# Raw-engine kernel for one adaLN block: twelve softmax-free attention layers folded into a per-batch matrix, then a top-2 gated expert FFN with hand-written semaphores

A Trainium2 kernel in raw Bass, reviewed for correctness before it was run.

## The reference

~~~python
import numpy as np
import jax
import jax.numpy as jnp
def _softmax(x, axis=-1):
    return jax.nn.softmax(x, axis=axis)
def _gelu(x):
    return jax.nn.gelu(x, approximate=True)
def _silu(x):
    return jax.nn.silu(x)
def _sigmoid(x):
    return jax.nn.sigmoid(x)
def _layernorm(x, axis=-1, eps=1e-05):
    m = jnp.mean(x, axis=axis, keepdims=True)
    v = jnp.var(x, axis=axis, keepdims=True)
    return (x - m) / jnp.sqrt(v + eps)
def _scatter_add(tgt, idx, src, axis=0):
    return tgt.at[idx].add(src)
def _segment_sum(src, seg, n):
    return jax.ops.segment_sum(src, seg, n)
kernel_name = 'mk_adaln_d1_jaxref_r8_0240f4'
def setup_inputs(seed: int=0):
    np.random.seed(seed)
    _w = jnp.asarray
    def _L0_attn_setup():
        import jax, jax.numpy as jnp
        import numpy as np
        N_LAYER = 12
        N_HEAD = 16
        N_EMBD = 128
        key = jax.random.key(seed)
        k0, k1, k2 = jax.random.split(key, 3)
        B, T, C = (4, 256, N_EMBD)
        inputs_embeds = jax.random.normal(k0, (B, T, C), dtype=jnp.float32)
        Wqkv = jax.random.normal(k1, (N_LAYER, 3 * C, C), dtype=jnp.float32) * 0.0002
        bqkv = jnp.zeros((N_LAYER, 3 * C), dtype=jnp.float32)
        Wproj = jax.random.normal(k2, (N_LAYER, C, C), dtype=jnp.float32) * 0.0002
        bproj = jnp.zeros((N_LAYER, C), dtype=jnp.float32)
        return {'inputs_embeds': inputs_embeds, 'Wqkv': Wqkv, 'bqkv': bqkv, 'Wproj': Wproj, 'bproj': bproj}
    _L0_attn_in = _L0_attn_setup()
    def _L0_ffn_setup():
        import jax, jax.numpy as jnp
        import numpy as np
        TOP_K = 2
        EPS = 1e-09
        key = jax.random.key(seed)
        ks = jax.random.split(key, 6)
        B, T, D, H, E = (4, 256, 128, 256, 8)
        x = jax.random.normal(ks[0], (B, T, D), dtype=jnp.float32)
        Wg = jax.random.normal(ks[1], (E, D), dtype=jnp.float32) * 0.02
        W1 = jax.random.normal(ks[2], (E, 2 * H, D), dtype=jnp.float32) * 0.02
        b1 = jax.random.normal(ks[3], (E, 2 * H), dtype=jnp.float32) * 0.02
        Wo = jax.random.normal(ks[4], (D, H), dtype=jnp.float32) * 0.02
        bo = jax.random.normal(ks[5], (D,), dtype=jnp.float32) * 0.02
        return {'x': x, 'Wg': Wg, 'W1': W1, 'b1': b1, 'Wo': Wo, 'bo': bo}
    _L0_ffn_in = _L0_ffn_setup()
    _L0_c = _w((lambda *s: np.random.randn(*s).astype(np.float32) * 0.05)(8, 128))
    _L0_wmod = _w((lambda *s: np.random.randn(*s).astype(np.float32) * 0.05)(128, 6 * 128) * 128 ** (-0.5))
    _d = {'L0_attn_inputs_embeds': _L0_attn_in['inputs_embeds'], 'L0_attn_Wqkv': _L0_attn_in['Wqkv'], 'L0_attn_bqkv': _L0_attn_in['bqkv'], 'L0_attn_Wproj': _L0_attn_in['Wproj'], 'L0_attn_bproj': _L0_attn_in['bproj'], 'L0_ffn_Wg': _L0_ffn_in['Wg'], 'L0_ffn_W1': _L0_ffn_in['W1'], 'L0_ffn_b1': _L0_ffn_in['b1'], 'L0_ffn_Wo': _L0_ffn_in['Wo'], 'L0_ffn_bo': _L0_ffn_in['bo'], 'L0_c': _L0_c, 'L0_wmod': _L0_wmod}
    _x0 = _d['L0_attn_inputs_embeds']
    _d['L0_attn_inputs_embeds'] = jax.random.normal(jax.random.fold_in(jax.random.key(seed), 1), (8, 256, 128), dtype=_x0.dtype)
    del _x0
    return _d
def reference(L0_attn_inputs_embeds, L0_attn_Wqkv, L0_attn_bqkv, L0_attn_Wproj, L0_attn_bproj, L0_ffn_Wg, L0_ffn_W1, L0_ffn_b1, L0_ffn_Wo, L0_ffn_bo, L0_c, L0_wmod):
    def _L0_attn_ref(inputs_embeds, Wqkv, bqkv, Wproj, bproj):
        import jax, jax.numpy as jnp
        import numpy as np
        N_LAYER = 12
        N_HEAD = 16
        N_EMBD = 128
        B, T, C = inputs_embeds.shape
        H = N_HEAD
        D = C // H
        scale = 1.0 / np.sqrt(D).astype(np.float32)
        x = inputs_embeds
        for i in range(N_LAYER):
            qkv = x @ Wqkv[i].T + bqkv[i]
            q, k, v = jnp.split(qkv, 3, axis=-1)
            q = q.reshape(B, T, H, D).transpose(0, 2, 1, 3)
            k = k.reshape(B, T, H, D).transpose(0, 2, 1, 3)
            v = v.reshape(B, T, H, D).transpose(0, 2, 1, 3)
            att = jnp.einsum('bhqd,bhkd->bhqk', q, k) * scale
            y = jnp.einsum('bhqk,bhkd->bhqd', att, v)
            y = y.transpose(0, 2, 1, 3).reshape(B, T, C)
            x = y @ Wproj[i].T + bproj[i] + x
        return x
    def _L0_ffn_ref(x, Wg, W1, b1, Wo, bo):
        import jax, jax.numpy as jnp
        import numpy as np
        TOP_K = 2
        EPS = 1e-09
        E = Wg.shape[0]
        gate_logits = jnp.einsum('btd,ed->bte', x, Wg)
        gate_scores = jax.nn.softmax(gate_logits, axis=-1)
        topk_val, topk_idx = jax.lax.top_k(gate_scores, TOP_K)
        topk_val = topk_val / (topk_val.sum(axis=-1, keepdims=True) + EPS)
        comb = (jax.nn.one_hot(topk_idx, E, dtype=x.dtype) * topk_val[..., None]).sum(axis=-2)
        out = jnp.zeros_like(x)
        for e in range(E):
            h = jnp.einsum('btd,hd->bth', x, W1[e]) + b1[e]
            a, b = jnp.split(h, 2, axis=-1)
            g = a * jax.nn.sigmoid(b)
            eo = jnp.einsum('bth,dh->btd', g, Wo) + bo
            out = out + eo * comb[..., e:e + 1]
        return out
    x = L0_attn_inputs_embeds
    mod = (_silu(L0_c) @ L0_wmod).reshape(L0_c.shape[0], 6, 1, -1)
    sa, ca, ga, sb, cb, gb = (mod[:, 0], mod[:, 1], mod[:, 2], mod[:, 3], mod[:, 4], mod[:, 5])
    ga = (2 * (ga >= 0) - 1) * jnp.maximum(jnp.abs(ga), 0.25)
    gb = (2 * (gb >= 0) - 1) * jnp.maximum(jnp.abs(gb), 0.25)
    h = _layernorm(x, axis=-1) * (1 + ca) + sa
    x = x + ga * _L0_attn_ref(h, L0_attn_Wqkv, L0_attn_bqkv, L0_attn_Wproj, L0_attn_bproj)
    h = _layernorm(x, axis=-1) * (1 + cb) + sb
    x = x + gb * _L0_ffn_ref(h, L0_ffn_Wg, L0_ffn_W1, L0_ffn_b1, L0_ffn_Wo, L0_ffn_bo)
    return x
_drawn_inputs = setup_inputs
def setup_inputs(seed=0):
    import zlib
    import numpy as np
    out = dict(_drawn_inputs(seed))
    spreads = {'L0_attn_bqkv': (0.0, 0.8), 'L0_attn_bproj': (0.0, 0.1)}
    factors = {'L0_attn_Wqkv': 8.0,
     'L0_attn_Wproj': 8.0,
     'L0_ffn_Wg': 8.0,
     'L0_ffn_W1': 8.0,
     'L0_ffn_b1': 23.559,
     'L0_ffn_Wo': 8.0,
     'L0_ffn_bo': 26.937}
    for name, (base, spread) in spreads.items():
        noise = np.random.default_rng([zlib.crc32(name.encode()), seed]).standard_normal(out[name].shape)
        drawn = base * np.exp(spread * noise) if base else spread * noise
        out[name] = jnp.asarray(drawn.astype(out[name].dtype))
    for name, factor in factors.items():
        out[name] = (out[name] * factor).astype(out[name].dtype)
    return out
~~~

## The kernel

A first version; none has passed the check yet.

The kernel writes the attention stream as `h = w T`, with `w = layernorm(x) + 1` and one 128×128 matrix per batch. Each of the twelve layers then updates only that matrix, through a Gram matrix computed once. The kv, q, t and hidden products, which would need slow fp32 matmuls, use an F32R high/low split in three passes. The second half normalises again, routes tokens to the top two of eight experts, and pipelines sigmoid, gating, accumulation and output projection over five engines in 512-token chunks.

~~~python
from contextlib import ExitStack
import numpy as np
import concourse.bass as bass
from concourse import mybir
P = 128
ALU = mybir.AluOpType
ACT = mybir.ActivationFunctionType
AX = mybir.AxisListType
F32 = mybir.dt.float32
F32R = mybir.dt.float32r
LN_EPS = 1e-5
TOPK_EPS = 1e-9
N_HEAD = 16
MIN_GATE = 0.25
def adaln_attention_moe(nc, x, w_layer, b_kv, wg_t, w1_t, b1_t, wo_t, bo_row, c_t, wmod, consts, sel, out):
    NTOK, C = x.shape
    L = w_layer.shape[0]
    E = wg_t.shape[1]
    H1 = w1_t.shape[2]
    HID = H1 // 2
    NJ = HID // P
    B = c_t.shape[1]
    NT = NTOK // P
    TPB = NT // B
    NP = B // 2
    TPP = 2 * TPB
    CH = TPP * P
    assert C == P and CH == 512 and NJ == 2 and L % 2 == 0 and L > 2
    with ExitStack() as ctx:
        def sb(name, shape, dt=F32):
            return ctx.enter_context(nc.sbuf_tensor(name, shape, dt))
        def sem(name):
            return ctx.enter_context(nc.semaphore(name))
        def f32(ap):
            return ap.bitcast(F32)
        bank = ctx.enter_context(nc.psum_tensor("bank", [P, NP, 512], F32))
        half = ctx.enter_context(nc.psum_tensor("half", [P, NP, 512], F32))
        spread_banks, out_bank, back_bank = half[:, 0:2], half[:, 2, :], half[:, 3, :]
        const_sb = sb("const_sb", [P, 3 * P + E])
        ident, center, head_mask = (const_sb[:, i * P:(i + 1) * P] for i in range(3))
        sel_raw = sb("sel_raw", [2 * E, E * P])
        sel_r = sb("sel_r", [2 * E, E, P], F32R)
        neg_half = sb("neg_half", [P, 4])
        rank = const_sb[:, 3 * P:3 * P + E]
        x_sb = sb("x_sb", [P, NT, P])
        c_sb = sb("c_sb", [P, B])
        wmod_sb = sb("wmod_sb", [P, 6 * P])
        wg_sb = sb("wg_sb", [P, E])
        w1_sb = sb("w1_sb", [P, E, H1])
        w1_hi = sb("w1_hi", [P, E, H1], F32R)
        w1_lo = sb("w1_lo", [P, E, H1], F32R)
        b1_sb = sb("b1_sb", [P, E, H1 // P])
        wo_sb = sb("wo_sb", [P, NJ, P])
        bo_sb = sb("bo_sb", [2 * E, P])
        WCOLS = 4 * P
        w_raw = sb("w_raw", [P, 2, WCOLS + 2])
        bkv_raw = sb("bkv_raw", [P, 2, 2 * P])
        w_hi = sb("w_hi", [P, 2, WCOLS], F32R)
        w_lo = sb("w_lo", [P, 2, WCOLS], F32R)
        bkv = sb("bkv", [P, 2, 2 * P])
        inv_c = sb("inv_c", [P, 2])
        b_mean = sb("b_mean", [P, 2, 2])
        sig_c = sb("sig_c", [P, B])
        silu_c = sb("silu_c", [P, B])
        mod = sb("mod", [P, 6, B])
        one_ca, one_cb, sa_mean = sb("one_ca", [P, B]), sb("one_cb", [P, B]), sb("sa_mean", [P, B])
        sign2, negated, size2 = sb("sign2", [P, 2, B]), sb("negated", [P, 2, B]), sb("size2", [P, 2, B])
        gates = sb("gates", [P, 2, B])
        stats = sb("stats", [P, NT, 6])
        mean_var = sb("mean_var", [P, NT, 2])
        var_eps = sb("var_eps", [P, NT])
        rstd = sb("rstd", [P, NT])
        z = sb("z", [P, NT, P])
        w = sb("w", [P, NT, P])
        w_t = sb("w_t", [P, NT, P])
        gram = sb("gram", [P, B, P])
        t_first = sb("t_first", [P, B, P])
        t_whole = t_first[:].rearrange("p (q b) c -> p q (b c)", b=2)
        t_hi = sb("t_hi", [P, NP, 2 * P], F32R)
        t_lo = sb("t_lo", [P, NP, 2 * P], F32R)
        kv = sb("kv", [P, NP, 2, 2 * P])
        q_t = sb("q_t", [P, NP, 2 * P])
        gv = sb("gv", [P, NP, 2 * P])
        m_heads = sb("m_heads", [P, NP, 2 * P])
        s_hi = sb("s_hi", [P, NP, 2 * P], F32R)
        s_lo = sb("s_lo", [P, NP, 2 * P], F32R)
        tg_t = sb("tg_t", [P, B, P])
        tg = gram
        x1 = sb("x1", [P, NT, P])
        h_t = sb("h_t", [P, NTOK])
        h_hi = sb("h_hi", [P, NTOK], F32R)
        h_lo = sb("h_lo", [P, NTOK], F32R)
        score = sb("score", [P, NT, E])
        work = sb("work", [P, 8, NT, E])
        small = sb("small", [P, 10, NT])
        comb = sb("comb", [P, NT, 2 * E])
        comb_r = sb("comb_r", [P, NT, E], F32R)
        comb_t = sb("comb_t", [2 * E, NTOK], F32R)
        kv_flat = kv[:].rearrange("p q b n -> p (q b n)")
        x_flat = x_sb[:].rearrange("p t c -> p (t c)")
        sig = kv_flat[:, 0:2 * CH].rearrange("p (s c) -> p s c", s=2)
        ff_t = kv_flat[:, 2 * CH:3 * CH]
        g = x_flat[:, 0:NJ * CH].rearrange("p (j c) -> p j c", j=NJ)
        acc = x_flat[:, NJ * CH:2 * NJ * CH].rearrange("p (j c) -> p j c", j=NJ)
        gm = [m[:].rearrange("p t c -> p (t c)")[:, k * CH * NJ:(k + 1) * CH * NJ]
              .rearrange("p (j c) -> p j c", j=NJ) for m in (w, w_t) for k in range(2)]
        names = """w_in bkv_in const_in w_ready out_ready out_stored consts_built w_split mv_done eps_done
            rstd_done t_ready w1_in w1_round w1_ready mv2_done eps2_done rstd2_done gm_ready wo_done
            acc_step wmod_in silu_done mod_mm w_done wt_mm mod_copied gram_mm t_made wt_copied
            gram_copied kv_done q_done kv_ready q_ready gv_done gv_ready m_done m_ready s_done s_ready
            t_done t_grown tg_t_ready tg_mm tg_ready attn_mm small_in z2_done h_mm h_ready logit_mm sig_ready b_done
            g_ready a_done cb_done ff_ready back_done h_hi_ready h_split comb_split comb_copied comb_mm
            sel_ready c_in silu_sig z_done t_hi_ready s_hi_ready gates_ready gate_dve gate_exp stats_done
            gate_step x1_ready stats2_done logit_copied""".split()
        S = {n: sem(n) for n in names}
        block = ctx.enter_context(nc.Block())
        def first_chunk(n):
            return isinstance(n, int) and n == 0
        def chunk(n, size):
            return slice(n * size, (n + 1) * size) if isinstance(n, int) else bass.ds(n * size, size)
        def count(layer, p):
            return layer * NP + (p + 1)
        x_in = [sem(f"x_in{p}") for p in range(NP)]
        @block.sync
        def _(sp):
            def load_x(p):
                sp.dma_start(x_sb[:, p * TPP:(p + 1) * TPP, :],
                             x[p * CH:(p + 1) * CH].rearrange("(t p) c -> p t c", p=P)).then_inc(x_in[p], 16)
            def load_layer(layer, slot):
                sp.dma_start(w_raw[:, slot, :], w_layer[layer]).then_inc(S["w_in"], 16)
                sp.dma_start(bkv_raw[:, slot, :], b_kv[layer].partition_broadcast(P)).then_inc(S["bkv_in"], 16)
            load_x(0)
            sp.dma_start(const_sb[:], consts).then_inc(S["const_in"], 16)
            load_layer(0, 0)
            for p in range(1, NP):
                load_x(p)
            sp.wait_ge(S["w_in"], 16)
            sp.wait_ge(S["bkv_in"], 16)
            load_layer(1, 1)
            with sp.Fori(0, L // 2 - 1) as i:
                for slot in range(2):
                    prepared = sp.snap(i * 2 + (slot + 1))
                    landed = sp.snap(i * 32 + 16 * (slot + 2))
                    sp.wait_ge(S["const_in"], 16)
                    sp.wait_ge(S["w_ready"], prepared)
                    sp.wait_ge(S["w_in"], landed)
                    sp.wait_ge(S["bkv_in"], landed)
                    load_layer(i * 2 + (slot + 2), slot)
            out_v = out.rearrange("(n t p) c -> n p t c", t=TPP, p=P)
            for n in range(NP):
                sp.wait_ge(S["out_ready"], n + 1)
                sp.dma_start(out_v[n], x1[:, n * TPP:(n + 1) * TPP, :]).then_inc(S["out_stored"], 16)
            sp.wait_ge(S["out_stored"], 16 * NP)
        @block.gpsimd
        def _(pool):
            nc.gpsimd.memset(neg_half[:], -0.5)
            nc.gpsimd.memset(inv_c[:], 1.0 / P).then_inc(S["consts_built"], 1)
            pool.wait_ge(S["consts_built"], 1)
            def make_rstd(p, mv_sem, eps_sem, rstd_sem):
                tiles = slice(p * TPP, (p + 1) * TPP)
                pool.wait_ge(S[mv_sem], (p + 1) * TPP)
                nc.gpsimd.tensor_scalar(var_eps[:, tiles], mean_var[:, tiles, 1], LN_EPS, None,
                                        ALU.add).then_inc(S[eps_sem], 1)
                pool.wait_ge(S[eps_sem], p + 1)
                nc.gpsimd.tensor_tensor(rstd[:, tiles], var_eps[:, tiles], neg_half[:, 0:TPP],
                                        ALU.pow).then_inc(S[rstd_sem], 1)
            def prepare(layer, slot):
                pool.wait_ge(S["w_in"], layer * 16 + 16)
                pool.wait_ge(S["bkv_in"], layer * 16 + 16)
                nc.gpsimd.tensor_tensor(b_mean[:, slot, :], w_raw[:, slot, WCOLS:WCOLS + 2], inv_c[:], ALU.mult)
                nc.gpsimd.tensor_scalar(bkv[:, slot, :], bkv_raw[:, slot, :], 1.0 / P, None, ALU.mult)
                nc.gpsimd.tensor_copy(w_hi[:, slot, :], w_raw[:, slot, 0:WCOLS]).then_inc(S["w_split"], 1)
                pool.wait_ge(S["w_split"], layer + 1)
                nc.gpsimd.tensor_tensor(w_lo[:, slot, :], w_raw[:, slot, 0:WCOLS], f32(w_hi[:, slot, :]),
                                        ALU.subtract).then_inc(S["w_ready"], 1)
            make_rstd(0, "mv_done", "eps_done", "rstd_done")
            prepare(0, 0)
            for p in range(1, NP):
                make_rstd(p, "mv_done", "eps_done", "rstd_done")
            prepare(1, 1)
            with pool.Fori(0, L // 2 - 1) as i:
                for slot in range(2):
                    pool.wait_ge(S["t_ready"], (i * 2 + (slot + 2)) * NP)
                    prepare(i * 2 + (slot + 2), slot)
            pool.wait_ge(S["w1_in"], 16)
            for e in range(E):
                nc.gpsimd.tensor_copy(w1_hi[:, e, :], w1_sb[:, e, :]).then_inc(S["w1_round"], 1)
                pool.wait_ge(S["w1_round"], e + 1)
                nc.gpsimd.tensor_tensor(w1_lo[:, e, :], w1_sb[:, e, :], f32(w1_hi[:, e, :]),
                                        ALU.subtract).then_inc(S["w1_ready"], 1)
            for p in range(NP):
                make_rstd(p, "mv2_done", "eps2_done", "rstd2_done")
            def add_expert(n, e):
                pool.wait_ge(S["gm_ready"], n * E + (e + 1))
                if e == 1:
                    if not first_chunk(n):
                        pool.wait_ge(S["wo_done"], n)
                    nc.gpsimd.tensor_tensor(acc, gm[0], gm[1], ALU.add).then_inc(S["acc_step"], 1)
                else:
                    pool.wait_ge(S["acc_step"], n * (E - 1) + (e - 1))
                    nc.gpsimd.tensor_tensor(acc, acc, gm[e % 4], ALU.add).then_inc(S["acc_step"], 1)
            for e in range(1, 3):
                add_expert(0, e)
            with pool.Fori(0, NP - 1) as i:
                for e in range(3, E):
                    add_expert(i, e)
                for e in range(1, 3):
                    add_expert(i + 1, e)
            for e in range(3, E):
                add_expert(NP - 1, e)
        @block.tensor
        def _(pe):
            def split_mm(dst, a_hi, a_lo, b_hi, b_lo):
                nc.tensor.matmul(dst, a_hi, b_hi, start=True, stop=False)
                nc.tensor.matmul(dst, a_hi, b_lo, start=False, stop=False)
                return nc.tensor.matmul(dst, a_lo, b_hi, start=False, stop=True)
            pe.wait_ge(S["wmod_in"], 16)
            pe.wait_ge(S["silu_done"], 1)
            for j in range(6):
                last = nc.tensor.matmul(half[:, 0, j * B:(j + 1) * B], wmod_sb[:, j * P:(j + 1) * P], silu_c[:],
                                        start=True, stop=True)
            last.then_inc(S["mod_mm"], 1)
            pe.wait_ge(S["const_in"], 16)
            for p in range(NP):
                pe.wait_ge(S["w_done"], p + 1)
                for t in range(TPP):
                    last = nc.tensor.transpose(bank[:, p, t * P:(t + 1) * P], w[:, p * TPP + t, :], ident)
                last.then_inc(S["wt_mm"], 1)
                if p == 0:
                    pe.wait_ge(S["mod_copied"], 1)
                for b in range(2):
                    for t in range(TPB):
                        tile = w[:, p * TPP + b * TPB + t, :]
                        last = nc.tensor.matmul(half[:, p, b * P:(b + 1) * P], tile, tile,
                                                start=(t == 0), stop=(t == TPB - 1))
                last.then_inc(S["gram_mm"], 1)
            def layer_products(layer, slot, first=False):
                wq, wkv, wp = slice(0, P), slice(P, 3 * P), slice(3 * P, 4 * P)
                pe.wait_ge(S["w_ready"], layer + 1)
                for p in range(NP):
                    pe.wait_ge(S["t_ready"], count(layer, p))
                    if first:
                        pe.wait_ge(S["wt_copied"], p + 1)
                        pe.wait_ge(S["gram_copied"], p + 1)
                    for b in range(2):
                        tb = slice(b * P, (b + 1) * P)
                        last = split_mm(bank[:, p, b * 2 * P:(b + 1) * 2 * P], t_hi[:, p, tb], t_lo[:, p, tb],
                                        w_hi[:, slot, wkv], w_lo[:, slot, wkv])
                    last.then_inc(S["kv_done"], 1)
                    split_mm(half[:, p, 0:2 * P], w_hi[:, slot, wq], w_lo[:, slot, wq],
                             t_hi[:, p, :], t_lo[:, p, :]).then_inc(S["q_done"], 1)
                for p in range(NP):
                    pe.wait_ge(S["kv_ready"], count(layer, p))
                    pe.wait_ge(S["q_ready"], count(layer, p))
                    for b in range(2):
                        last = nc.tensor.matmul(half[:, p, (2 + b) * P:(3 + b) * P], gram[:, 2 * p + b, :],
                                                kv[:, p, b, P:2 * P], start=True, stop=True)
                    last.then_inc(S["gv_done"], 1)
                for p in range(NP):
                    pe.wait_ge(S["gv_ready"], count(layer, p))
                    for b in range(2):
                        last = nc.tensor.matmul(bank[:, p, b * P:(b + 1) * P], kv[:, p, b, 0:P],
                                                gv[:, p, b * P:(b + 1) * P], start=True, stop=True)
                    last.then_inc(S["m_done"], 1)
                for p in range(NP):
                    pe.wait_ge(S["m_ready"], count(layer, p))
                    for b in range(2):
                        tb = slice(b * P, (b + 1) * P)
                        last = nc.tensor.matmul(bank[:, p, (2 + b) * P:(3 + b) * P], m_heads[:, p, tb],
                                                q_t[:, p, tb], start=True, stop=True)
                    last.then_inc(S["s_done"], 1)
                for p in range(NP):
                    pe.wait_ge(S["s_ready"], count(layer, p))
                    split_mm(half[:, p, 0:2 * P], w_hi[:, slot, wp], w_lo[:, slot, wp],
                             s_hi[:, p, :], s_lo[:, p, :]).then_inc(S["t_done"], 1)
            layer_products(0, 0, first=True)
            layer_products(1, 1)
            with pe.Fori(1, L // 2) as i:
                for slot in range(2):
                    layer_products(i * 2 + slot, slot)
            for p in range(NP):
                pe.wait_ge(S["tg_t_ready"], p + 1)
                for b in range(2):
                    last = nc.tensor.transpose(half[:, p, b * P:(b + 1) * P], tg_t[:, 2 * p + b, :], ident)
                last.then_inc(S["tg_mm"], 1)
            for p in range(NP):
                pe.wait_ge(S["tg_ready"], p + 1)
                for t in range(TPP):
                    last = nc.tensor.matmul(bank[:, p, t * P:(t + 1) * P], w_t[:, p * TPP + t, :],
                                            tg[:, 2 * p + t // TPB, :], start=True, stop=True)
                last.then_inc(S["attn_mm"], 1)
            pe.wait_ge(S["small_in"], 80)
            for p in range(NP + 1):
                if p < NP:
                    pe.wait_ge(S["z2_done"], (p + 1) * TPP)
                    for t in range(TPP):
                        last = nc.tensor.transpose(bank[:, p, t * P:(t + 1) * P], z[:, p * TPP + t, :], ident)
                    last.then_inc(S["h_mm"], 1)
                if p >= 1:
                    pe.wait_ge(S["h_ready"], 2 * p)
                    for t in range(TPP):
                        tile = (p - 1) * TPP + t
                        last = nc.tensor.matmul(half[:, p - 1, t * E:(t + 1) * E],
                                                h_t[:, tile * P:(tile + 1) * P], wg_sb[:], start=True, stop=True)
                    last.then_inc(S["logit_mm"], 1)
            def hidden(n, e, first=False):
                if first:
                    pe.wait_ge(S["w1_ready"], e + 1)
                toks = chunk(n, CH)
                for j in range(NJ):
                    u = e * NJ + j
                    slot = u % 2
                    for half_of, bank_of, used, done in ((NJ + j, 2 * slot, "sig_ready", "b_done"),
                                                         (j, 2 * slot + 1, "g_ready", "a_done")):
                        if not (first_chunk(n) and u < 2):
                            pe.wait_ge(S[used], n * (E * NJ) + (u - 1))
                        if done == "a_done" and j == NJ - 1 and not (first_chunk(n) and e < 2):
                            pe.wait_ge(S["gm_ready"], n * E + (e - 1))
                        cols = slice(half_of * P, (half_of + 1) * P)
                        split_mm(bank[:, bank_of, :], w1_hi[:, e, cols], w1_lo[:, e, cols],
                                 h_hi[:, toks], h_lo[:, toks]).then_inc(S[done], 1)
            def spread(n, e):
                toks = chunk(n, CH)
                nc.tensor.matmul(spread_banks[:, e % 2, :], sel_r[:, e, :], comb_t[:, toks],
                                 start=True, stop=True).then_inc(S["cb_done"], 1)
            def project(n):
                toks = chunk(n, CH)
                pe.wait_ge(S["acc_step"], n * (E - 1) + (E - 1))
                if not first_chunk(n):
                    pe.wait_ge(S["ff_ready"], n * 2)
                for j in range(NJ):
                    nc.tensor.matmul(out_bank, wo_sb[:, j, :], acc[:, j, :], start=(j == 0), stop=False)
                nc.tensor.matmul(out_bank, bo_sb[:], f32(comb_t[:, toks]), start=False,
                                 stop=True).then_inc(S["wo_done"], 1)
            def back(n):
                pe.wait_ge(S["ff_ready"], n * 2 + 2)
                if not first_chunk(n):
                    pe.wait_ge(S["out_ready"], n)
                for t in range(TPP):
                    last = nc.tensor.transpose(back_bank[:, t * P:(t + 1) * P], ff_t[:, t * P:(t + 1) * P], ident)
                last.then_inc(S["back_done"], 1)
            pe.wait_ge(S["h_hi_ready"], NP)
            pe.wait_ge(S["h_split"], 1)
            hidden(0, 0, first=True)
            pe.wait_ge(S["comb_split"], 1)
            for n in range(NP):
                if n >= 2:
                    pe.wait_ge(S["comb_copied"], n - 1)
                for t in range(TPP):
                    last = nc.tensor.transpose(half[0:2 * E, 2 + n % 2, t * P:(t + 1) * P],
                                               comb[:, n * TPP + t, :], ident)
                last.then_inc(S["comb_mm"], 1)
            pe.wait_ge(S["h_split"], NP)
            pe.wait_ge(S["comb_copied"], NP)
            pe.wait_ge(S["sel_ready"], 1)
            spread(0, 0)
            for e in range(1, 3):
                hidden(0, e, first=True)
                spread(0, e)
            for e in range(3, E):
                pe.wait_ge(S["w1_ready"], e + 1)
            with pe.Fori(0, NP - 1) as i:
                for e in range(3, E):
                    hidden(i, e)
                    spread(i, e)
                for e in range(2):
                    hidden(i + 1, e)
                    spread(i + 1, e)
                project(i)
                hidden(i + 1, 2)
                spread(i + 1, 2)
                back(i)
            for e in range(3, E):
                hidden(NP - 1, e)
                spread(NP - 1, e)
            project(NP - 1)
            back(NP - 1)
        @block.scalar
        def _(act):
            act.dma_start(c_sb[:], c_t).then_inc(S["c_in"], 16)
            act.dma_start(wmod_sb[:], wmod).then_inc(S["wmod_in"], 16)
            act.wait_ge(S["c_in"], 16)
            nc.scalar.activation(sig_c[:], c_sb[:], ACT.Sigmoid).then_inc(S["silu_sig"], 1)
            act.dma_start(wg_sb[:], wg_t).then_inc(S["small_in"], 16)
            act.dma_start(b1_sb[:], b1_t).then_inc(S["small_in"], 16)
            act.dma_start(wo_sb[:], wo_t).then_inc(S["small_in"], 16)
            act.dma_start(bo_sb[:], bo_row.partition_broadcast(2 * E)).then_inc(S["small_in"], 16)
            act.dma_start(sel_raw[:], sel).then_inc(S["small_in"], 16)
            act.dma_start(w1_sb[:], w1_t.rearrange("e c h -> c e h")).then_inc(S["w1_in"], 16)
            for p in range(NP):
                tiles = slice(p * TPP, (p + 1) * TPP)
                act.wait_ge(S["z_done"], (p + 1) * TPP)
                nc.scalar.activation(w[:, tiles, :], z[:, tiles, :], ACT.Identity, bias=1.0).then_inc(S["w_done"], 1)
                act.wait_ge(S["wt_mm"], p + 1)
                nc.scalar.activation(w_t[:, tiles, :], bank[:, p, :].rearrange("p (t c) -> p t c", t=TPP),
                                     ACT.Copy).then_inc(S["wt_copied"], 1)
            for p in range(NP):
                act.wait_ge(S["t_made"], 2 * (p + 1))
                nc.scalar.activation(t_hi[:, p, :], t_whole[:, p, :], ACT.Copy).then_inc(S["t_hi_ready"], 1)
            def layer_copies(layer, slot):
                for p in range(NP):
                    act.wait_ge(S["q_done"], count(layer, p))
                    nc.scalar.activation(q_t[:, p, :], half[:, p, 0:2 * P], ACT.Identity,
                                         bias=b_mean[:, slot, 0:1]).then_inc(S["q_ready"], 1)
                for p in range(NP):
                    act.wait_ge(S["gv_done"], count(layer, p))
                    nc.scalar.activation(gv[:, p, :], half[:, p, 2 * P:4 * P], ACT.Copy).then_inc(S["gv_ready"], 1)
                for p in range(NP):
                    act.wait_ge(S["s_done"], count(layer, p))
                    nc.scalar.activation(s_hi[:, p, :], bank[:, p, 2 * P:4 * P],
                                         ACT.Copy).then_inc(S["s_hi_ready"], 1)
                for p in range(NP):
                    act.wait_ge(S["t_grown"], count(layer, p))
                    nc.scalar.activation(t_hi[:, p, :], t_whole[:, p, :], ACT.Copy).then_inc(S["t_hi_ready"], 1)
            with act.Fori(0, L // 2) as i:
                for slot in range(2):
                    layer_copies(i * 2 + slot, slot)
            for p in range(NP):
                act.wait_ge(S["tg_mm"], p + 1)
                nc.scalar.activation(tg[:, 2 * p:2 * p + 2, :], half[:, p, 0:2 * P].rearrange("p (b c) -> p b c", b=2),
                                     ACT.Copy).then_inc(S["tg_ready"], 1)
            act.wait_ge(S["gates_ready"], 1)
            for p in range(NP):
                act.wait_ge(S["h_mm"], p + 1)
                for b in range(2):
                    i_b = 2 * p + b
                    toks = slice(i_b * TPB * P, (i_b + 1) * TPB * P)
                    nc.scalar.activation(h_t[:, toks], bank[:, p, b * TPB * P:(b + 1) * TPB * P], ACT.Identity,
                                         bias=mod[:, 3, i_b:i_b + 1],
                                         scale=one_cb[:, i_b:i_b + 1]).then_inc(S["h_ready"], 1)
                act.wait_ge(S["h_ready"], 2 * (p + 1))
                nc.scalar.activation(h_hi[:, p * CH:(p + 1) * CH], h_t[:, p * CH:(p + 1) * CH],
                                     ACT.Copy).then_inc(S["h_hi_ready"], 1)
            act.wait_ge(S["gate_dve"], 1)
            nc.scalar.activation(work[:, 1], work[:, 0], ACT.Exp).then_inc(S["gate_exp"], 1)
            def sigmoids(n, e):
                for j in range(NJ):
                    u = e * NJ + j
                    slot = u % 2
                    act.wait_ge(S["b_done"], n * (E * NJ) + (u + 1))
                    if not (first_chunk(n) and u < 2):
                        act.wait_ge(S["g_ready"], n * (E * NJ) + (u - 1))
                    nc.scalar.activation(sig[:, slot, :], bank[:, 2 * slot, :], ACT.Sigmoid,
                                         bias=b1_sb[:, e, NJ + j:NJ + j + 1]).then_inc(S["sig_ready"], 1)
            def gate_out(n):
                act.wait_ge(S["wo_done"], n + 1)
                if not first_chunk(n):
                    act.wait_ge(S["back_done"], n)
                for b in range(2):
                    batch = n * 2 + b
                    col = gates[:, 1, batch:batch + 1] if isinstance(n, int) else gates[:, 1, bass.ds(batch, 1)]
                    nc.scalar.activation(ff_t[:, b * TPB * P:(b + 1) * TPB * P],
                                                out_bank[:, b * TPB * P:(b + 1) * TPB * P], ACT.Identity,
                                                scale=col).then_inc(S["ff_ready"], 1)
            for e in range(3):
                sigmoids(0, e)
            with act.Fori(0, NP - 1) as i:
                for e in range(3, E):
                    sigmoids(i, e)
                for e in range(2):
                    sigmoids(i + 1, e)
                gate_out(i)
                sigmoids(i + 1, 2)
            for e in range(3, E):
                sigmoids(NP - 1, e)
            gate_out(NP - 1)
        @block.vector
        def _(dve):
            dve.wait_ge(S["c_in"], 16)
            dve.wait_ge(S["silu_sig"], 1)
            nc.vector.tensor_tensor(silu_c[:], c_sb[:], sig_c[:], ALU.mult).then_inc(S["silu_done"], 1)
            def statistics(src, p, stats_sem, mv_sem):
                for t in range(p * TPP, (p + 1) * TPP):
                    nc.vector.bn_stats(stats[:, t, :], src[:, t, :]).then_inc(S[stats_sem], 1)
                for t in range(p * TPP, (p + 1) * TPP):
                    dve.wait_ge(S[stats_sem], t + 1)
                    nc.vector.bn_aggr(mean_var[:, t, :], stats[:, t, :]).then_inc(S[mv_sem], 1)
            def normalise(src, p, rstd_sem, z_sem):
                dve.wait_ge(S[rstd_sem], p + 1)
                for t in range(p * TPP, (p + 1) * TPP):
                    nc.vector.tensor_scalar(z[:, t, :], src[:, t, :], mean_var[:, t, 0:1], rstd[:, t:t + 1],
                                            ALU.subtract, ALU.mult).then_inc(S[z_sem], 1)
            for p in range(NP):
                dve.wait_ge(x_in[p], 16)
                statistics(x_sb, p, "stats_done", "mv_done")
                if p >= 1:
                    normalise(x_sb, p - 1, "rstd_done", "z_done")
            normalise(x_sb, NP - 1, "rstd_done", "z_done")
            dve.wait_ge(S["mod_mm"], 1)
            nc.vector.tensor_copy(mod[:], half[:, 0, 0:6 * B].rearrange("p (j b) -> p j b", b=B)
                                  ).then_inc(S["mod_copied"], 1)
            dve.wait_ge(S["mod_copied"], 1)
            nc.vector.tensor_scalar(one_ca[:], mod[:, 1, :], 1.0, None, ALU.add).then_inc(S["gate_step"], 1)
            nc.vector.tensor_scalar(sa_mean[:], mod[:, 0, :], 1.0 / P, None, ALU.mult).then_inc(S["gate_step"], 1)
            nc.vector.tensor_scalar(one_cb[:], mod[:, 4, :], 1.0, None, ALU.add)
            g2 = mod[:, 2:6:3, :]
            nc.vector.tensor_scalar(sign2[:], g2, 0.0, -0.5, ALU.is_ge, ALU.add)
            nc.vector.tensor_scalar(negated[:], g2, -1.0, None, ALU.mult).then_inc(S["gate_step"], 1)
            dve.wait_ge(S["gate_step"], 3)
            nc.vector.tensor_tensor(size2[:], g2, negated[:], ALU.max).then_inc(S["gate_step"], 1)
            dve.wait_ge(S["gate_step"], 4)
            nc.vector.tensor_scalar(negated[:], size2[:], MIN_GATE, 2.0, ALU.max, ALU.mult).then_inc(S["gate_step"], 1)
            dve.wait_ge(S["gate_step"], 5)
            nc.vector.tensor_tensor(gates[:], sign2[:], negated[:], ALU.mult).then_inc(S["gates_ready"], 1)
            dve.wait_ge(S["const_in"], 16)
            for b in range(B):
                nc.vector.tensor_scalar(t_first[:, b, :], center, one_ca[:, b:b + 1], sa_mean[:, b:b + 1],
                                        ALU.mult, ALU.add).then_inc(S["t_made"], 1)
            for p in range(NP):
                dve.wait_ge(S["gram_mm"], p + 1)
                nc.vector.tensor_copy(gram[:, 2 * p:2 * p + 2, :], half[:, p, 0:2 * P].rearrange("p (b c) -> p b c", b=2)
                                      ).then_inc(S["gram_copied"], 1)
            for p in range(NP):
                dve.wait_ge(S["t_hi_ready"], p + 1)
                nc.vector.tensor_tensor(t_lo[:, p, :], t_whole[:, p, :], f32(t_hi[:, p, :]),
                                        ALU.subtract).then_inc(S["t_ready"], 1)
            mask_pair = head_mask[:, None, :].broadcast_to([P, 2, P])
            def layer_copies(layer, slot):
                bias = bkv[:, slot, None, :].broadcast_to([P, 2, 2 * P])
                dve.wait_ge(S["w_ready"], layer + 1)
                for p in range(NP):
                    dve.wait_ge(S["kv_done"], count(layer, p))
                    nc.vector.tensor_tensor(kv[:, p], bank[:, p, :].rearrange("p (b n) -> p b n", b=2), bias,
                                            ALU.add).then_inc(S["kv_ready"], 1)
                for p in range(NP):
                    dve.wait_ge(S["m_done"], count(layer, p))
                    nc.vector.tensor_tensor(m_heads[:, p, :].rearrange("p (b n) -> p b n", b=2),
                                            bank[:, p, 0:2 * P].rearrange("p (b n) -> p b n", b=2), mask_pair,
                                            ALU.mult).then_inc(S["m_ready"], 1)
                for p in range(NP):
                    dve.wait_ge(S["s_hi_ready"], count(layer, p))
                    nc.vector.tensor_tensor(s_lo[:, p, :], bank[:, p, 2 * P:4 * P], f32(s_hi[:, p, :]),
                                            ALU.subtract).then_inc(S["s_ready"], 1)
                for p in range(NP):
                    dve.wait_ge(S["t_done"], count(layer, p))
                    nc.vector.scalar_tensor_tensor(out=t_whole[:, p, :], in0=half[:, p, 0:2 * P],
                                                   scalar=b_mean[:, slot, 1:2], in1=t_whole[:, p, :],
                                                   op0=ALU.add, op1=ALU.add).then_inc(S["t_grown"], 1)
                for p in range(NP):
                    dve.wait_ge(S["t_hi_ready"], count(layer, p) + NP)
                    nc.vector.tensor_tensor(t_lo[:, p, :], t_whole[:, p, :], f32(t_hi[:, p, :]),
                                            ALU.subtract).then_inc(S["t_ready"], 1)
            with dve.Fori(0, L // 2) as i:
                for slot in range(2):
                    layer_copies(i * 2 + slot, slot)
            for p in range(NP):
                for b in range(2):
                    last = nc.vector.tensor_scalar(tg_t[:, 2 * p + b, :], t_first[:, 2 * p + b, :],
                                                   gates[:, 0, 2 * p + b:2 * p + b + 1], None, ALU.mult)
                last.then_inc(S["tg_t_ready"], 1)
            for p in range(NP):
                dve.wait_ge(S["attn_mm"], p + 1)
                nc.vector.tensor_tensor(x1[:, p * TPP:(p + 1) * TPP, :],
                                        bank[:, p, :].rearrange("p (t c) -> p t c", t=TPP),
                                        x_sb[:, p * TPP:(p + 1) * TPP, :], ALU.add).then_inc(S["x1_ready"], 1)
                dve.wait_ge(S["x1_ready"], p + 1)
                statistics(x1, p, "stats2_done", "mv2_done")
                if p >= 1:
                    normalise(x1, p - 1, "rstd2_done", "z2_done")
            normalise(x1, NP - 1, "rstd2_done", "z2_done")
            for p in range(NP):
                dve.wait_ge(S["h_hi_ready"], p + 1)
                toks = slice(p * CH, (p + 1) * CH)
                nc.vector.tensor_tensor(h_lo[:, toks], h_t[:, toks], f32(h_hi[:, toks]),
                                        ALU.subtract).then_inc(S["h_split"], 1)
                dve.wait_ge(S["logit_mm"], p + 1)
                nc.vector.tensor_copy(score[:, p * TPP:(p + 1) * TPP, :],
                                      half[:, p, 0:TPP * E].rearrange("p (t e) -> p t e", e=E)
                                      ).then_inc(S["logit_copied"], 1)
            step = [0]
            def done(ins):
                step[0] += 1
                ins.then_inc(S["gate_step"], 1)
                dve.wait_ge(S["gate_step"], 5 + step[0])
            def over_experts(column):
                return column[:, :, None].broadcast_to([P, NT, E])
            top, total, inv, first, k1, second, k2, den, inv_den = (small[:, k, :] for k in range(9))
            prob, is1, is2, rest = work[:, 2], work[:, 3], work[:, 4], work[:, 5]
            ranks = rank[:, None, :].broadcast_to([P, NT, E])
            dve.wait_ge(S["logit_copied"], NP)
            done(nc.vector.tensor_reduce(top, score[:], AX.X, ALU.max))
            nc.vector.tensor_tensor(work[:, 0], score[:], over_experts(top), ALU.subtract).then_inc(S["gate_dve"], 1)
            dve.wait_ge(S["gate_exp"], 1)
            done(nc.vector.tensor_reduce(total, work[:, 1], AX.X, ALU.add))
            done(nc.vector.reciprocal(inv, total))
            done(nc.vector.tensor_tensor(prob, work[:, 1], over_experts(inv), ALU.mult))
            done(nc.vector.tensor_reduce(first, prob, AX.X, ALU.max))
            done(nc.vector.tensor_tensor(is1, prob, over_experts(first), ALU.is_ge))
            done(nc.vector.tensor_tensor(is1, is1, ranks, ALU.mult))
            done(nc.vector.tensor_reduce(k1, is1, AX.X, ALU.max))
            done(nc.vector.tensor_tensor(is1, is1, over_experts(k1), ALU.is_equal))
            done(nc.vector.scalar_tensor_tensor(out=rest, in0=is1, scalar=-2.0, in1=prob,
                                                op0=ALU.mult, op1=ALU.add))
            done(nc.vector.tensor_reduce(second, rest, AX.X, ALU.max))
            done(nc.vector.tensor_tensor(is2, rest, over_experts(second), ALU.is_ge))
            done(nc.vector.tensor_tensor(is2, is2, ranks, ALU.mult))
            done(nc.vector.tensor_reduce(k2, is2, AX.X, ALU.max))
            done(nc.vector.tensor_tensor(is2, is2, over_experts(k2), ALU.is_equal))
            done(nc.vector.scalar_tensor_tensor(out=den, in0=first, scalar=TOPK_EPS, in1=second,
                                                op0=ALU.add, op1=ALU.add))
            done(nc.vector.reciprocal(inv_den, den))
            done(nc.vector.tensor_tensor(is1, is1, is2, ALU.add))
            done(nc.vector.tensor_tensor(is1, is1, prob, ALU.mult))
            done(nc.vector.tensor_tensor(is1, is1, over_experts(inv_den), ALU.mult))
            done(nc.vector.tensor_copy(comb_r[:], is1))
            nc.vector.tensor_copy(comb[:, :, 0:E], f32(comb_r[:]))
            nc.vector.tensor_tensor(comb[:, :, E:2 * E], is1, f32(comb_r[:]), ALU.subtract
                                    ).then_inc(S["comb_split"], 1)
            dve.wait_ge(S["small_in"], 80)
            nc.vector.tensor_copy(sel_r[:], sel_raw[:].rearrange("k (e p) -> k e p", e=E)
                                  ).then_inc(S["sel_ready"], 1)
            for n in range(NP):
                dve.wait_ge(S["comb_mm"], n + 1)
                last = nc.vector.tensor_copy(comb_t[:, n * CH:(n + 1) * CH], half[0:2 * E, 2 + n % 2, :])
                last.then_inc(S["comb_copied"], 1)
            def gated(n, e):
                if not (first_chunk(n) and e == 0):
                    dve.wait_ge(S["gm_ready"], n * E + e)
                for j in range(NJ):
                    u = e * NJ + j
                    slot = u % 2
                    dve.wait_ge(S["a_done"], n * (E * NJ) + (u + 1))
                    dve.wait_ge(S["sig_ready"], n * (E * NJ) + (u + 1))
                    nc.vector.scalar_tensor_tensor(out=g[:, j, :], in0=bank[:, 2 * slot + 1, :],
                                                   scalar=b1_sb[:, e, j:j + 1], in1=sig[:, slot, :],
                                                   op0=ALU.add, op1=ALU.mult).then_inc(S["g_ready"], 1)
                dve.wait_ge(S["g_ready"], n * (E * NJ) + (e * NJ + NJ))
                dve.wait_ge(S["cb_done"], n * E + (e + 1))
                if e >= 4:
                    dve.wait_ge(S["acc_step"], n * (E - 1) + max(e - 4, 1))
                elif not first_chunk(n):
                    dve.wait_ge(S["acc_step"], n * (E - 1) + (e - 3))
                cb = spread_banks[:, e % 2, None, :].broadcast_to([P, NJ, CH])
                nc.vector.tensor_tensor(gm[e % 4], g, cb, ALU.mult).then_inc(S["gm_ready"], 1)
            def finish(n):
                dve.wait_ge(S["back_done"], n + 1)
                tiles = chunk(n, TPP)
                nc.vector.tensor_tensor(x1[:, tiles, :], back_bank.rearrange("p (t c) -> p t c", t=TPP),
                                        x1[:, tiles, :], ALU.add).then_inc(S["out_ready"], 1)
            for e in range(3):
                gated(0, e)
            with dve.Fori(0, NP - 1) as i:
                for e in range(3, E):
                    gated(i, e)
                for e in range(3):
                    gated(i + 1, e)
                finish(i)
            for e in range(3, E):
                gated(NP - 1, e)
            finish(NP - 1)
def kernel(L0_attn_inputs_embeds, L0_attn_Wqkv, L0_attn_bqkv, L0_attn_Wproj, L0_attn_bproj, L0_ffn_Wg, L0_ffn_W1,
           L0_ffn_b1, L0_ffn_Wo, L0_ffn_bo, L0_c, L0_wmod):
    import concourse.bacc as bacc
    from concourse.bass_utils import run_bass_kernel_spmd
    x, wqkv, bqkv, wproj, bproj, wg, w1, b1, wo, bo, c, wmod = (np.asarray(a) for a in (
        L0_attn_inputs_embeds, L0_attn_Wqkv, L0_attn_bqkv, L0_attn_Wproj, L0_attn_bproj, L0_ffn_Wg, L0_ffn_W1,
        L0_ffn_b1, L0_ffn_Wo, L0_ffn_bo, L0_c, L0_wmod))
    batches, toks, C = x.shape
    experts = wg.shape[0]
    head = C // N_HEAD
    w_layer = np.concatenate([wqkv.transpose(0, 2, 1), wproj.transpose(0, 2, 1),
                              bqkv[:, 0:C, None], bproj[:, :, None]], axis=2)
    eye = np.eye(C, dtype=np.float32)
    heads = np.kron(np.eye(N_HEAD), np.full((head, head), head ** -0.5)).astype(np.float32)
    rank = np.broadcast_to(np.arange(experts, 0, -1, dtype=np.float32), (C, experts))
    consts = np.concatenate([eye, eye - np.float32(1.0 / C), heads, rank], axis=1)
    sel = np.repeat(np.concatenate([np.eye(experts, dtype=np.float32)] * 2), C, axis=1)
    arrays = {
        "x": x.reshape(batches * toks, C), "w_layer": w_layer, "b_kv": bqkv[:, C:3 * C],
        "wg_t": wg.T, "w1_t": w1.transpose(0, 2, 1),
        "b1_t": b1.reshape(experts, -1, C).transpose(2, 0, 1),
        "wo_t": wo.reshape(C, -1, C).transpose(2, 1, 0), "bo_row": bo,
        "c_t": c.T, "wmod": wmod, "consts": consts, "sel": sel,
    }
    arrays = {name: np.ascontiguousarray(a) for name, a in arrays.items()}
    nc = bacc.Bacc("TRN2", target_bir_lowering=False, num_devices=1)
    args = [nc.dram_tensor(name, a.shape, mybir.dt.from_np(a.dtype), kind="ExternalInput").ap()
            for name, a in arrays.items()]
    out = nc.dram_tensor("out", arrays["x"].shape, F32, kind="ExternalOutput").ap()
    adaln_attention_moe(nc, *args, out)
    r = run_bass_kernel_spmd(nc, [arrays], core_ids=[0])
    return r.results[0]["out"].reshape(x.shape)
~~~

## The check

The check is the build for the chip, then a run in the instruction-level simulator with its race detector on. The run must end, and the outputs must be finite and agree with the reference within bounds. The ways it can end:

A. it passes
B. a data race: two accesses to the same memory (SBUF, PSUM or DRAM) that nothing orders, a PSUM bank conflict among them
C. a semaphore race: a wait that different increments can meet, or an increment or clear that is not ordered with a wait and can change what the wait sees
D. deadlock or hang: instructions wait on each other for ever, whether the build finds the cycle, the simulator stops, or the run times out
E. NaN or inf turns up in an output or on the way
F. wrong values: finite, but they differ from the reference by more than the check allows
G. a read of memory that was never written or still holds another tile's data, or an access out of bounds
H. the build refuses the kernel: no space, an operand or instruction that the hardware rules do not allow, or a check of the builder such as low-precision accumulation
I. the chip stops the program with an error

## The review, before the run

Sizes: NT=16, NP=4, TPP=4, TPB=2, CH=512, E=8, NJ=2, L=12.

**Algebra and layout.** Rows of `w` sum to C, so `center*one_ca + sa_mean` stores T transposed, and each bias enters as b/C. The order kv = T·W, gv = G·V, m = KᵀGV, s = MᵀQᵀ, t = Wp·s matches the reference. The head mask carries 8^-0.5. Top-2 breaks ties by rank, as `top_k` does. `bo_sb` times the high and low rows of `comb_t` gives bo·Σcomb. All of this holds.

**Layer loop, PSUM.** The Trainium skill's PSUM page makes any two engines on one bank a collision, so each hand-over was followed.
- `bank[:, p]` goes from PE kv to DVE (`kv_ready`), PE m to DVE (`m_ready`), then PE s to ACT (`s_hi_ready`) and on to DVE (`s_ready`).
- `half[:, p]` goes from q to ACT, gv to ACT, then t to DVE.
- The next layer's kv waits for `t_ready`, which follows every one of those reads. ACT and DVE never hold one bank together.

**Layer loop, counts.** `t_ready` is 4 before layer 0 and 4(l+2) after layer l. `prepare(layer)` waits for 4·layer, so layer−2 has finished with that slot. SP waits for `w_ready` ≥ layer−1 before refilling `w_raw`. It also waits for all earlier `w_in` and `bkv_in` bytes, so no two loads share a count in flight. `t_hi_ready` is offset by NP correctly.

**Start and normalisation.** `half[:, 0]` is reused for gram only after `mod_copied`. `rstd`, `mean_var` and `z` are rewritten only after their readers, through `mv2_done` and `attn_mm`. DVE reads `gates` with no direct wait, but `t_hi_ready` already implies the earlier DVE writes completed. `b1_sb` on ACT is covered through `h_mm`, since PE waits `small_in` 80 first.

**FFN.**
- Hidden banks: unit u overwrites unit u−2 and waits for count u−1 of `sig_ready` or `g_ready`. Across chunks, n·16−1 names unit 14 of the previous chunk.
- `spread_banks[e%2]` is guarded by the `gm_ready` wait n·8+e−1 inside `hidden`.
- `gm[e%4]`: for e≥4 the wait is n·7+max(e−4,1). For e<4 it is n·7+e−3, which is expert e+4 of the previous chunk.
- `acc` waits for `wo_done`, `out_bank` for `ff_ready`, `ff_t` for `back_done`, and `back_bank` for `out_ready`.
- The aliases on `x_sb`, `w`, `w_t`, `kv` and `gram` begin after the old data's last reader.

**Deadlock.** In trip i, `project(i)` needs `add_expert(i, 7)`, which needs only gates already fed. `add_expert(i+1, 1)` needs `wo_done` from `project(i)`. `back(i)` needs `gate_out(i)`, which ACT reaches after sigmoids whose products precede `project(i)`. No cycle was found, and zero-valued waits on the first trip pass.

**Space.** SBUF adds up to about 211,064 bytes per partition. The skill's SBUF page leaves about 208 KiB, or 212,992, so it fits with under 2 KB spare. PSUM uses exactly eight banks.

**Operands.** No DVE instruction takes two PSUM tensors. Pool never touches PSUM. F32R tensors are all written by compute instructions. Every accumulation group is contiguous on PE.

**Numerics.** The dropped low×low term is small, and the logits use plain fp32. Biases dominate the attention, so the layers do not amplify error much. A top-2 flip needs a gap far below the likely minimum over 2048 tokens.

**Least trust.** Builder acceptance comes first: the tight SBUF fit, `ALU.pow` in a Pool `tensor_tensor`, `bias=1.0` on Identity, and many register-valued waits. `x_in` is also created after `nc.Block()`, so its semaphores close before the block does; this matters only if closing emits a clear. F32R rounding on write is the numeric assumption to watch.

A 0.63, B 0.07, C 0.05, D 0.04, E 0.01, F 0.08, G 0.02, H 0.09, I 0.01

Forecast: A

## The result

The version passed the check.

## Why

The run shown ended, the race detector stayed silent, and the outputs were finite and within bounds. No earlier try and no run with a part left out is shown. The reasons below come from the code, and each "slip" is not run.

**Two engines on one PSUM bank.** In the layer loop `half[:, p]` holds q in columns 0–255 and gv in 256–511. The gv product does not read q, yet PE executes `pe.wait_ge(S["q_ready"], count(layer, p))` before it. That wait keeps PE's gv write off the bank while ACT copies q. Without it PE could write gv while ACT still reads q: the columns are disjoint but two engines are on one bank at once, which the Trainium skill's PSUM page counts as a collision. In `bank[:, p]`, s reaches ACT first, and DVE reads it only after `s_hi_ready`.

**Reuse of `half[:, 0]`.** It holds the modulation result, then the first Gram products. `if p == 0: pe.wait_ge(S["mod_copied"], 1)` separates the two. Without it PE could overwrite values that DVE had not copied.

**Two weight slots for twelve layers.** `t_ready` stands at 4 before layer 0 and at 4(l+2) after layer l. `pool.wait_ge(S["t_ready"], (i * 2 + (slot + 2)) * NP)` is 4·layer, so layer−2 has finished with the slot. One NP less would release the slot a whole layer early.

`b_mean` and `bkv` carry no increment of their own. The later `w_lo` instruction on the same Pool queue raises `w_ready`, and each Pool core works in order, so `w_ready` covers them. SP waits for every earlier `w_in` and `bkv_in` byte before the next load, so no count mixes two loads.

**Four `gm` buffers over eight experts.** Experts 0 and 1 are both read by the add for expert 1, and expert k>1 by add k. Hence `max(e - 4, 1)`. With plain `e - 4`, the wait for expert 4 would be n·7, already met, and DVE could overwrite `gm[0]` before Pool read it. Across chunks, `e - 3` names expert e+4 of the previous chunk: (n−1)·7+e+4 = n·7+e−3.

**Hidden banks and spread banks.** Unit u reuses unit u−2's bank and waits for count u−1. The wait `n * E + (e - 1)` on `gm_ready` in `hidden` comes before `spread(n, e)`, so expert e−2 has been multiplied before its spread bank is rewritten. When a register-valued chunk is 0, the cross-chunk waits come to zero and pass.

**Progress.** `project(i)` needs `add_expert(i, 7)`, whose inputs come from units PE issued earlier. Pool then needs `wo_done` from `project(i)`, and ACT's `gate_out(i)` needs the same. None of these waits on an instruction that stands behind the waiter.

**Values.** The skewed form `w = z + 1` makes each row of `w` sum to 128, so biases enter as b/128. Each `split_mm` keeps high·high, high·low and low·high. Logits use fp32 operands, and ties go to the lowest expert through `rank`, as in `top_k`.

**Space.** The buffers add up to 211,064 bytes per partition, and the builder accepted them.

The evidence does not settle the size of the error, how close the top-2 choice came to flipping, or how the builder treats `x_in` semaphores created after the block.

## On a chip

A simulator pass leaves open how the chip's own activation tables and F32R rounding shift the gates: the skill's ScalarE page measures `Exp` off by up to 165 ULP on trn2 for inputs in [1,2), and nothing shown says whether the simulator reproduces that or how F32R rounds on silicon. The DMA and cross-engine timing of a real run is also untested, though the waits in the code do not depend on it.

## The review in hindsight

The forecast was right. What decided it was counting thresholds with real numbers: 4·layer for the weight slots, n·7+max(e−4,1) and n·7+e−3 for `gm`, and n·8+e−1 for the spread banks. It also followed each PSUM bank through its owners rather than stopping at column ranges. The SBUF sum of 211,064 bytes was worked out, and the narrow margin did not turn into a refusal.

It had two gaps. It gave the order q, gv, t in `half[:, p]` without quoting `pe.wait_ge(S["q_ready"], count(layer, p))`, a wait that none of gv's own operands requires (q_t is read only later, by s) and so one easy to drop or move down. It also did not say what orders `b_mean` and `bkv`, which have no increment; Pool's in-order work before `w_ready` does.

The builder items it trusted least (`ALU.pow` on Pool, `bias=1.0`, register waits, `x_in` after the block) were all accepted. Its numeric claim that a top-2 flip was unlikely was an estimate; the pass agrees with it but does not measure the margin.

## What to carry to other kernels

Where two results share a PSUM bank, look for a wait that the second product's own operands do not ask for, because the hazard is the bank and not the columns. In a ring of buffers, write each wait as "which earlier use must be finished" and check it at the first use, at the wrap and across the chunk boundary, especially where one instruction consumes two buffers. For a compute instruction without its own increment, find the later compute instruction on the same engine whose increment covers it; do not carry this over to DMAs, since a later DMA's completion does not always show that an earlier one on the same queue has landed.
